# A change to a kernel

A Trainium2 kernel in raw Bass. Each change is traced through the code before it is run; then its result is given, and at the end why.

## The inputs

The reference program's inputs, by name, type and shape:

~~~text
x: float32 [8, 56, 256]
ctx_2048: float32 [8, 1500, 256]
mask_BxS2_bk0: bool [8, 1500]
L0_ffn_router_w: float32 [8, 256]
L0_ffn_down_w: float32 [8, 16, 256]
L0_ffn_up_w: float32 [8, 256, 16]
L1_ffn_router_w: float32 [16, 256]
L1_ffn_w_gate: float32 [16, 256, 176]
L1_ffn_w_up: float32 [16, 256, 176]
L1_ffn_w_down: float32 [16, 176, 256]
L1_ffn_sh_gate: float32 [256, 704]
L1_ffn_sh_up: float32 [256, 704]
L1_ffn_sh_down: float32 [704, 256]
L1_ffn_sh_gate_w: float32 [256, 1]
L2_xattn_Wq: float32 [256, 256]
L2_xattn_bq: float32 [256]
L2_xattn_Wkv: float32 [256, 512]
L2_xattn_bkv: float32 [512]
L2_xattn_Wp: float32 [256, 256]
L2_xattn_bp: float32 [256]
L2_ffn_router_w: float32 [8, 256]
L2_ffn_w1: float32 [8, 256, 64]
L2_ffn_w2: float32 [8, 64, 256]
L2_ffn_w3: float32 [8, 256, 64]
L3_xattn_wq: float32 [256, 2048]
L3_xattn_wk: float32 [256, 512]
L3_xattn_wv: float32 [256, 512]
L3_xattn_wo: float32 [2048, 256]
L3_xattn_wk_ctx: float32 [256, 512]
L3_xattn_wv_ctx: float32 [256, 512]
L3_xattn_q_norm_w: float32 [128]
L3_xattn_k_norm_w: float32 [128]
L3_ffn_gate_w: float32 [256, 16]
L3_ffn_w1: float32 [16, 256, 128]
L3_ffn_w2: float32 [16, 128, 256]
L3_ffn_w3: float32 [16, 256, 128]
L3_ffn_ws1: float32 [256, 256]
L3_ffn_ws2: float32 [256, 256]
L3_ffn_ws3: float32 [256, 256]
~~~

## The kernel

This version passes the check below. Parts that the changes do not touch are left out, as marked.

~~~python
from contextlib import ExitStack
import numpy as np
import concourse.bass as bass
from concourse import mybir
F32 = mybir.dt.float32
F32R = mybir.dt.float32r
BF16 = mybir.dt.bfloat16
FP16 = mybir.dt.float16
U8 = mybir.dt.uint8
U16 = mybir.dt.uint16
ALU = mybir.AluOpType
ACT = mybir.ActivationFunctionType
# ... lines 13 to 17 left out
NT = B * SLOT // 128
TOK = NT * 128
# ... lines 20 to 28 left out
        self.sem, self.base = sem, 0
    def at(self, n):
        return self.base + n
# ... lines 32 to 35 left out
        self.sem, self.n = sem, 0
# ... lines 37 to 44 left out
        core.signals[name] = Signal(core.ctx.enter_context(core.nc.semaphore(name)))
    return core.signals[name]
def open_core(nc, ctx, dram):
    core = Core()
    core.nc, core.ctx, core.dram, core.signals = nc, ctx, dram, {}
    def sb(name, shape, dt):
        return ctx.enter_context(nc.sbuf_tensor(name, shape, dt))
    core.x = sb("x_tok", [128, NT, D], F32)
    core.hn = sb("h_tok", [128, NT, D], F32)
    core.hT = sb("h_dim", [128, KC, TOK], F32)
    core.ident = sb("ident", [128, 128], F32)
    core.ident_b = sb("ident_b", [128, 128], BF16)
    core.halfneg = sb("halfneg", [128, 32], F32)
    core.pick = sb("pick", [128, 2], F32)
    core.dve = Chain(ctx.enter_context(nc.semaphore("dve_step")))
    core.act = Chain(ctx.enter_context(nc.semaphore("act_step")))
    core.pool = Chain(ctx.enter_context(nc.semaphore("pool_step")))
    return core
def stage_start(core):
# ... lines 64 to 66 left out
    with nc.Block() as block:
# ... lines 68 to 82 left out
        def _(dve):
# ... lines 84 to 86 left out
            dve.tensor_copy(core.ident_b[:, :], core.ident[:, :]).then_inc(zeroed.sem, 1)
    loaded.close(16 * (B + 2))
    zeroed.close(3)
def stage_norm(core):
# ... lines 91 to 93 left out
    with ExitStack() as st:
# ... lines 95 to 98 left out
        ps = st.enter_context(nc.psum_tensor(f"ln_ps{normed.base}", [128, KC, TOK], F32))
# ... lines 100 to 135 left out
    sig = {n: signal(core, n) for n in (
        "ctx_loaded", "ctxT_loaded", "mask_loaded", "mask_ready", "ma_scored", "ma_max", "ma_exp",
        "ma_turned", "ma_probs_dve", "ma_probs_act", "ma_read", "ma_added")}
# ... lines 139 to 233 left out
                    for c in range(4 * r, 4 * r + 4):
                        last = pe.transpose(ps[0:CH, t % 2, r, (c % 4) * 128:(c % 4 + 1) * 128],
                                            probs[:, t % 2, c * CH:(c + 1) * CH], core.ident[:, :])
                    last.then_inc(sig["ma_turned"].sem, 1)
                for j in range(2):
                    b = 2 * t + j
                    pe.wait_ge(core.cN_loaded[b % 4].sem, core.cN_loaded[b % 4].at(16 * (b // 4 + 1)))
                if t >= 2:
                    pe.wait_ge(sig["ma_added"].sem, sig["ma_added"].at(t - 1))
                for c in range(NCH):
                    if c == 0:
                        pe.wait_ge(sig["ma_probs_dve"].sem, sig["ma_probs_dve"].at(2 * t + 1))
                    if c == 4:
                        pe.wait_ge(sig["ma_probs_act"].sem, sig["ma_probs_act"].at(t + 1))
                    if c == 8:
                        pe.wait_ge(sig["ma_probs_dve"].sem, sig["ma_probs_dve"].at(2 * t + 2))
                    for j in range(2):
                        b = 2 * t + j
                        last = pe.matmul(po[SLOT * j:SLOT * (j + 1), t % 2, 0:D],
                                         probsT[:, c, SLOT * j:SLOT * (j + 1)], cN[:, b % 4, c, :],
                                         start=(c == 0), stop=(c == NCH - 1))
                last.then_inc(sig["ma_read"].sem, 1)
    sig["mask_loaded"].close(32); sig["mask_ready"].close(2)
    for n, k in (("ma_scored", NT), ("ma_max", NT), ("ma_exp", NT), ("ma_turned", NB * NT), ("ma_probs_dve", 2 * NT),
                 ("ma_probs_act", NT), ("ma_read", NT), ("ma_added", NT)):
        sig[n].close(k)
    for s in core.cN_loaded:
        s.close(32)
def spread(ap, axis, n):
    ap = ap.unsqueeze(axis)
    shape = list(ap.shape)
    shape[axis] = n
    return ap.broadcast_to(shape)
def split3(core, dve, parts, value, rest):
    core.dve.link(dve, dve.tensor_copy(parts[0], value))
    core.dve.link(dve, dve.tensor_tensor(rest, value, parts[0], ALU.subtract))
    core.dve.link(dve, dve.tensor_copy(parts[1], rest))
    core.dve.link(dve, dve.tensor_tensor(rest, rest, parts[1], ALU.subtract))
    core.dve.link(dve, dve.tensor_copy(parts[2], rest))
def stage_experts(core, tag, experts, top, chunks, gated, weighing, low=False, shared=None):
    nc, dram = core.nc, core.dram
    E = experts
    ER = E + (shared == "sigmoid")
    G = E + (shared is not None)
    WID = (2 * KC * 128 if gated else KC * 128) + D
    RING = 4
    names = ("ex_logits", "ex_shift", "ex_exp", "ex_parts", "ex_gatesT", "ex_gates", "ex_consts",
             "ex_cast", "ex_hi", "ex_lo", "ex_h_hi", "ex_hidden", "ex_silu", "ex_used", "ex_act", "ex_down", "ex_router_loaded")
    sig = {n: signal(core, n) for n in names}
    wsig = [signal(core, f"ex_weights_loaded{j}") for j in range(RING)]
    with ExitStack() as st:
        def sb(name, shape, dt):
            return st.enter_context(nc.sbuf_tensor(tag + name, shape, dt))
        rw = sb("rw", [128, KC, ER], F32)
        tri = sb("tri", [128, E, E], F32)
        lg = sb("lg", [128, NT, ER], F32)
        mx = sb("mx", [128, NT], F32)
        sh = sb("sh", [128, NT, ER], F32)
        es = sb("es", [128, NT, E], F32)
        es1 = sb("es1", [128, NT, 1], F32)
        over = sb("over", [128, NT, E, E], F32)
        same = sb("same", [128, NT, E, E], F32)
        rank = sb("rank", [128, NT, E], F32)
        norm = sb("norm", [128, NT], F32)
        gates = sb("gates", [128, NT, G], F32)
        rest = sb("rest", [128, NT, G], F32)
        parts = sb("parts", [128, NT, 3, G], BF16)
        gT = sb("gT", [3 * G, TOK], BF16)
        w = sb("w", [128, RING, WID], F32)
        rep = sb("rep", [3 * G, RING, 128], BF16)
        sg = sb("sg", [128, 2, B * S], F32)
        hid = sb("hid", [128, 2, B * S], BF16 if low else F32)
        a = sb("a", [128, 2, TOK], F32)
        HID = WID - D
        if not low:
            hTp = sb("hTp", [128, 2, KC, TOK], F32R)
            wp = sb("wp", [128, 2, 2, HID], F32R)
        if low:
            hTb = sb("hTb", [128, KC, TOK], BF16)
            wb = sb("wb", [128, 2, 2 * KC * 128 + D], BF16)
# ... lines 314 to 321 stand in the diff
        @block.sync
        def _(sp):
            sp.dma_start(rw[:, :, :], dram[tag + "router"]).then_inc(sig["ex_router_loaded"].sem, 16)
            sp.dma_start(tri[:, :, :], dram[f"tri{E}"]).then_inc(sig["ex_router_loaded"].sem, 16)
            for c in range(chunks):
                if c >= RING:
                    sp.wait_ge(sig["ex_down"].sem, sig["ex_down"].at(c - RING + 1))
                load = wsig[c % RING]
                sp.dma_start(w[:, c % RING, :], dram[tag + "w"][c]).then_inc(load.sem, 16)
                sp.dma_start(rep[:, c % RING, :].bitcast(U16), dram[tag + "rep"][:, c * 128:(c + 1) * 128]).then_inc(load.sem, 16)
        def loaded(eng, c):
            eng.wait_ge(wsig[c % RING].sem, wsig[c % RING].at(32 * (c // RING + 1)))
        @block.vector
        def _(dve):
            link = lambda ins: core.dve.link(dve, ins)
            if low:
                dve.tensor_copy(hTb[:, :, :], core.hT[:, :, :]).then_inc(sig["ex_consts"].sem, 1)
            def w_lo(c):
                if low or c >= chunks:
                    return
                dve.wait_ge(sig["ex_hi"].sem, sig["ex_hi"].at(c + 1))
                dve.tensor_tensor(wp[:, c % 2, 1, :], w[:, c % RING, 0:HID], wp[:, c % 2, 0, :], ALU.subtract)\
                   .then_inc(sig["ex_lo"].sem, 1)
            dve.memset(a[:, :, :], 0.0).then_inc(sig["ex_consts"].sem, 1)
            if not low:
                dve.wait_ge(sig["ex_h_hi"].sem, sig["ex_h_hi"].at(1))
                dve.tensor_tensor(hTp[:, 1, :, :], core.hT[:, :, :], hTp[:, 0, :, :], ALU.subtract)\
                   .then_inc(sig["ex_consts"].sem, 1)
                w_lo(0)
                w_lo(1)
            dve.wait_ge(sig["ex_logits"].sem, sig["ex_logits"].at(1))
            link(dve.tensor_copy(lg[:, :, :], logits))
            link(dve.tensor_reduce(mx[:, :], lg[:, :, 0:E], AX.X, ALU.max))
            if shared == "sigmoid":
                dve.tensor_scalar(sh[:, :, E:ER], lg[:, :, E:ER], -1.0, None, ALU.mult)\
                   .then_inc(sig["ex_shift"].sem, 1)
            dve.tensor_tensor(sh[:, :, 0:E], lg[:, :, 0:E], spread(mx[:, :], 2, E), ALU.subtract)\
               .then_inc(sig["ex_shift"].sem, 1)
            dve.wait_ge(sig["ex_router_loaded"].sem, sig["ex_router_loaded"].at(32))
            mine, other = spread(lg[:, :, 0:E], 3, E), spread(lg[:, :, 0:E], 2, E)
            dve_over = dve.tensor_tensor(over[:, :, :, :], other, mine, ALU.is_gt)
            link(dve_over)
            link(dve.tensor_tensor(same[:, :, :, :], other, mine, ALU.is_equal))
            link(dve.tensor_tensor(same[:, :, :, :], same[:, :, :, :], spread(tri[:, :, :], 1, NT), ALU.mult))
            link(dve.tensor_tensor(over[:, :, :, :], over[:, :, :, :], same[:, :, :, :], ALU.add))
            link(dve.tensor_reduce(rank[:, :, :], over[:, :, :, :], AX.X, ALU.add))
            link(dve.tensor_scalar(rank[:, :, :], rank[:, :, :], float(top), None, ALU.is_lt))
            dve.wait_ge(sig["ex_exp"].sem, sig["ex_exp"].at(1 + (shared == "sigmoid")))
            if weighing == "chosen":
                link(dve.tensor_tensor(es[:, :, :], es[:, :, :], rank[:, :, :], ALU.mult))
            link(dve.tensor_reduce(norm[:, :], es[:, :, :], AX.X, ALU.add))
            link(dve.reciprocal(norm[:, :], norm[:, :]))
            link(dve.tensor_tensor(gates[:, :, 0:E], es[:, :, :], spread(norm[:, :], 2, E), ALU.mult))
            if weighing != "chosen":
                link(dve.tensor_tensor(gates[:, :, 0:E], gates[:, :, 0:E], rank[:, :, :], ALU.mult))
            if weighing == "renormed":
                link(dve.tensor_reduce(norm[:, :], gates[:, :, 0:E], AX.X, ALU.add))
                link(dve.tensor_scalar(norm[:, :], norm[:, :], 1e-9, None, ALU.max))
                link(dve.reciprocal(norm[:, :], norm[:, :]))
                link(dve.tensor_tensor(gates[:, :, 0:E], gates[:, :, 0:E], spread(norm[:, :], 2, E), ALU.mult))
            if shared == "sigmoid":
                link(dve.tensor_scalar(es1[:, :, :], es1[:, :, :], 1.0, None, ALU.add))
                link(dve.reciprocal(gates[:, :, E:G], es1[:, :, :]))
            elif shared == "one":
                link(dve.memset(gates[:, :, E:G], 1.0))
            split3(core, dve, [parts[:, :, n, :] for n in range(3)], gates[:, :, :], rest[:, :, :])
            dve.tensor_copy(rest[:, :, :], gates[:, :, :]).then_inc(sig["ex_parts"].sem, 1)
            dve.wait_ge(sig["ex_gatesT"].sem, sig["ex_gatesT"].at(1))
            dve.tensor_copy(gT[:, :], gps).then_inc(sig["ex_gates"].sem, 1)
            for c in range(chunks):
                if low:
                    loaded(dve, c)
                    if c >= 2:
                        dve.wait_ge(sig["ex_down"].sem, sig["ex_down"].at(c - 1))
                    link(dve.tensor_copy(wb[:, c % 2, :], w[:, c % RING, :]))
                    dve.tensor_copy(wd[:, c % 2, :], wb[:, c % 2, WID - D:WID]).then_inc(sig["ex_cast"].sem, 1)
                dve.wait_ge(sig["ex_silu"].sem, sig["ex_silu"].at(c + 1))
                if gated:
                    link(dve.tensor_tensor(hid[:, c % 2, :], sg[:, c % 2, :], psw[:, c % 2, 1, 0:B * S], ALU.mult))
                if c >= 2:
                    dve.wait_ge(sig["ex_down"].sem, sig["ex_down"].at(c - 1))
                src = hid if gated else sg
                dve.tensor_tensor(tok(a[:, c % 2, :]), src[:, c % 2, :].rearrange("p (b s) -> p b s", s=S),
                                  psw[:, c % 2, 2, 0:B * S].rearrange("p (b s) -> p b s", s=S),
                                  ALU.mult).then_inc(sig["ex_act"].sem, 1)
                w_lo(c + 2)
            dve.wait_ge(sig["ex_down"].sem, sig["ex_down"].at(chunks))
            dve.tensor_tensor(core.x[:, :, :], psy[:, :, :], core.x[:, :, :], ALU.add).then_inc(sig["ex_used"].sem, 1)
        @block.scalar
        def _(act):
            def w_hi(c):
                if low or c >= chunks:
                    return
                loaded(act, c)
                act.activation(wp[:, c % 2, 0, :], w[:, c % RING, 0:HID], ACT.Copy).then_inc(sig["ex_hi"].sem, 1)
            if not low:
                act.activation(hTp[:, 0, :, :], core.hT[:, :, :], ACT.Copy).then_inc(sig["ex_h_hi"].sem, 1)
                w_hi(0)
                w_hi(1)
            act.wait_ge(sig["ex_shift"].sem, sig["ex_shift"].at(1 + (shared == "sigmoid")))
            act.activation(es[:, :, :], sh[:, :, 0:E], ACT.Exp).then_inc(sig["ex_exp"].sem, 1)
            if shared == "sigmoid":
                act.activation(es1[:, :, :], sh[:, :, E:ER], ACT.Exp).then_inc(sig["ex_exp"].sem, 1)
            for c in range(chunks):
                act.wait_ge(sig["ex_hidden"].sem, sig["ex_hidden"].at(c + 1))
                if c >= 2:
                    act.wait_ge(sig["ex_act"].sem, sig["ex_act"].at(c - 1))
                act.activation(sg[:, c % 2, :], psw[:, c % 2, 0, 0:B * S], ACT.Silu).then_inc(sig["ex_silu"].sem, 1)
                w_hi(c + 2)
        @block.tensor
        def _(pe):
            pe.wait_ge(sig["ex_router_loaded"].sem, sig["ex_router_loaded"].at(32))
            for t in range(NT):
                for k in range(KC):
# ... lines 436 to 451 stand in the diff
                    pe.wait_ge(sig["ex_cast"].sem, sig["ex_cast"].at(c + 1))
                else:
                    pe.wait_ge(sig["ex_lo"].sem, sig["ex_lo"].at(c + 1))
                for n in range(2 if gated else 1):
                    passes = [(k, x, y) for k in range(KC) for x, y in (PASSES[:1] if low else PASSES)]
                    for k, x, y in passes:
                        at = (n * KC + k) * 128
# ... lines 459 to 466 stand in the diff
                for t in range(NT):
# ... lines 468 to 477 stand in the diff
                 ("ex_gates", 1), ("ex_consts", 2), ("ex_hi", chunks * (not low)), ("ex_lo", chunks * (not low)),
                 ("ex_h_hi", 1 - low), ("ex_cast", chunks * low), ("ex_hidden", chunks),
                 ("ex_silu", chunks), ("ex_used", 1), ("ex_act", chunks), ("ex_down", chunks),
                 ("ex_router_loaded", 32)):
        sig[n].close(k)
    for j in range(RING):
        wsig[j].close(32 * len(range(j, chunks, RING)))
EXPERTS = {
    "L0": (8, 2, 16, 0), "L1": (16, 4, 176, 704), "L2": (8, 2, 64, 0), "L3": (16, 4, 128, 256)}
def chunks_of(tag):
    e, _, i, s = EXPERTS[tag]
    return -(-(e * i + s) // 128)
H2 = 16
HD2 = D // H2
KEYS = B * M
QC = 4
TQ = B * S
INV127 = 1.0 / 127.0
NC2 = KEYS // CH
HALFK = KEYS // 2
SEG = 500
UN = HALFK // SEG
PART = 3 * HD2
ROWS = PART + 2
KBUF, QBUF = 3, 4
RING = 20
QUADS = NC2 // 4
TILES = 7
GPH = NC2 // 2
SLOTS = (0, 1, 2)
COLS = 2 * UN
AHEAD = 9
BEHIND = 3
VPART = 4
TURNS = "ABAPABABAPABAABAPABABAPABAABAPABABAPABA"
def stage_keys(core):
    nc, dram = core.nc, core.dram
    NG = KEYS // (QC * CH)
    names = ("lin_w", "lin_bias", "made", "copied", "kv_quantised", "turned", "kv_hi", "kv_lo", "kv_v_read",
             "kv_c_hi", "kv_c_lo", "kv_scaled", "kv_rounded")
    sig = {n: signal(core, n) for n in names}
    stored_v = [signal(core, f"v_stored{j}") for j in range(2)]
    stored_k = [signal(core, f"k_stored{j}") for j in range(2)]
    minus_stored = signal(core, "stored_once")
    with ExitStack() as st:
        sb = lambda n, s, d: st.enter_context(nc.sbuf_tensor("kv_" + n, s, d))
        w = sb("w", [128, KC, 2 * D], F32)
        bias = sb("bias", [3, 2 * D], F32)
        b_h = sb("b_h", [3, 2 * D], BF16)
        b_3 = sb("b_3", [128, 2 * D], F32R)
        ones = sb("ones", [128, 128], F32R)
        wp = sb("wp", [128, 2, KC, 2 * D], F32R)
        cp = sb("cp", [128, 2, 2, KC, QC * CH], F32R)
        kv = sb("kv", [CH, 2, QC, 2 * D], F32)
        am = sb("am", [CH, QC * H2], F32)
        sc = sb("sc", [CH, 2, QC * H2], F32)
        rs = sb("rs", [CH, 2, QC * H2], F32)
        k16 = sb("k16", [CH, 2, QC * D], FP16)
        kq = sb("kq", [CH, 2, QC * D], F32)
        kT = sb("kT", [128, 2, 2, KC, QC * CH], F32R)
        va = sb("va", [CH, D], F32)
        minus = sb("minus", [2, HALFK // 10], F32)
        ps = st.enter_context(nc.psum_tensor("kv_ps", [128, 2, 512], F32))
        pt = st.enter_context(nc.psum_tensor("kv_pt", [128, 2, KC, 512], F32))
        queries = Queries(core, st)
        block = st.enter_context(nc.Block())
        heads = lambda ap: ap.rearrange("p (n d) -> p n d", d=HD2)
        def store_k(sp, q):
            sp.wait_ge(sig["kv_lo"].sem, sig["kv_lo"].at(q + 1))
            if q >= 2:
                sp.wait_ge(stored_k[q % 2].sem, stored_k[q % 2].at(64 * (q // 2)))
            n = QC // 2 * CH
            for p in range(2):
                for h in range(KC):
                    sp.dma_start(dram["k_parts"][p, :, h * 128:(h + 1) * 128, q * n:(q + 1) * n].rearrange("a r n -> r a n"),
                                 kT[:, q % 2, p, h, :].rearrange("r (a n) -> r a n", a=2).bitcast(F32))\
                      .then_inc(stored_k[q % 2].sem, 16)
        def keys_hi(act, q):
            act.wait_ge(sig["turned"].sem, sig["turned"].at(q + 1))
            if q >= 2:
# ... lines 558 to 740 left out
    at = SLOT * (h % 2)
# ... lines 742 to 746 left out
class Queries:
    def __init__(self, core, st):
        self.core = core
        nc = core.nc
        names = ("q_w", "q_bias", "q_made", "q_ready", "q_turned", "q_copied", "q_stored")
        self.sig = {n: signal(core, n) for n in names}
# ... lines 753 to 765 left out
        core, sig = self.core, self.sig
# ... lines 767 to 769 left out
        core, sig = self.core, self.sig
# ... lines 771 to 777 left out
        core, sig = self.core, self.sig
# ... lines 779 to 782 left out
        core, sig = self.core, self.sig
# ... lines 784 to 791 left out
        core, sig, q = self.core, self.sig, self.q
# ... lines 793 to 803 left out
    def turned(self, pe):
        core, sig = self.core, self.sig
        pe.wait_ge(sig["q_ready"].sem, sig["q_ready"].at(1))
        for k in range(KC):
            for t in range(NT):
                last = pe.transpose(self.ps[:, k * TOK + t * 128:k * TOK + (t + 1) * 128],
# ... lines 810 to 812 left out
        sig = self.sig
# ... lines 814 to 837 left out
    sem = {n: core.ctx.enter_context(nc.semaphore(n)) for n in names}
# ... lines 839 to 1168 left out
    sig = {n: signal(core, n) for n in names}
# ... lines 1170 to 1300 left out
def stage_grouped_attention(core):
# ... lines 1302 to 1306 left out
    sem = {n: core.ctx.enter_context(nc.semaphore(n)) for n in names}
    scale = HDG ** -0.5
    with ExitStack() as st:
# ... lines 1310 to 1394 left out
        def _(pe):
# ... lines 1396 to 1465 left out
            def products(b, k, chunks):
                m = UNITS * b + 2 * k + 2
                if chunks[0] == 0:
# ... lines 1469 to 1472 left out
                for c in chunks:
# ... lines 1474 to 1476 left out
                if chunks[-1] == NCH:
# ... lines 1478 to 1683 left out
    sig = {n: signal(core, n) for n in ("lin_w", "made", "gi_out")}
# ... lines 1685 to 1720 left out
def build(nc, dram):
    with ExitStack() as ctx:
        core = open_core(nc, ctx, dram)
        core.cT_loaded = [ctx.enter_context(nc.semaphore(f"ctxT_loaded{j}")) for j in range(NT)]
        core.cN_loaded = [Signal(ctx.enter_context(nc.semaphore(f"ctx_loaded{j}"))) for j in range(4)]
# ... lines 1726 to 1747 left out
        def layer5(core):
            stage_norm(core)
            stage_experts(core, "L2", 8, 2, chunks_of("L2"), True, "chosen", low=True)
        with ExitStack() as low:
            core.vmax = low.enter_context(nc.sbuf_tensor("vmax", [128, D], F32))
# ... lines 1753 to 1759 left out
            core.qop = low.enter_context(nc.sbuf_tensor("q_operand", [128, QBUF, TOK], F32R))
            core.kop = low.enter_context(nc.sbuf_tensor("k_operand", [128, KBUF, HALFK], F32R))
            core.kload = [ctx.enter_context(nc.semaphore(f"keys_loaded{j}")) for j in range(2 * KBUF)]
            core.qload = [ctx.enter_context(nc.semaphore(f"queries_loaded{j}")) for j in range(QBUF)]
            core.wp = low.enter_context(nc.sbuf_tensor("p_w", [128, KC, D], F32))
            core.bp = low.enter_context(nc.sbuf_tensor("p_bias", [3, D], F32))
            core.bp_h = low.enter_context(nc.sbuf_tensor("p_b_h", [3, D], BF16))
            core.bp_3 = low.enter_context(nc.sbuf_tensor("p_b_3", [3, D], BF16))
            core.ones_p = low.enter_context(nc.sbuf_tensor("p_ones", [3, 128], BF16))
            core.oT = low.enter_context(nc.sbuf_tensor("p_oT", [128, KC, TOK], F32))
            layer4(core)
        late, late_w = ExitStack(), ExitStack()
        core.qT = late.enter_context(nc.sbuf_tensor("q_heads", [128, B, HG, S], F32))
        core.kT = late.enter_context(nc.sbuf_tensor("own_keys", [128, B, KG, S], F32))
        core.wq, core.wk, core.wv = (late_w.enter_context(nc.sbuf_tensor("L3_" + n, [128, KC, m], F32))
                                     for n, m in (("wq", QW), ("wk", KW), ("wv", KW)))
# ... lines 1776 to 1794 left out
def layouts(i):
# ... lines 1796 to 1803 left out
    def pack(tag, hidden, down):
        n = chunks_of(tag) * 128
        e, _, per, sh = EXPERTS[tag]
        wide = [np.concatenate([h, np.zeros((D, n - h.shape[1]), np.float32)], 1) for h in hidden]
# ... lines 1808 to 1867 left out
~~~

## The check

Each version is built for the chip and then run in the instruction-level simulator with its race detector on. The run must end, and the outputs must be finite and agree with the reference within bounds. A version can fail by a data race, a semaphore race, a deadlock, NaN or inf, wrong values, a read of memory that it has not written, or a refusal by the build. The simulator fills memory that was never written with NaN and refuses most reads of bytes that still belong to an earlier tile.

## Change 1, to the kernel above

~~~diff
--- before.py
+++ after.py
@@ -314,8 +314,8 @@
             wd = sb("wd", [128, 2, D], F32)
         psw = st.enter_context(nc.psum_tensor(tag + "psw", [128, 2, 3, 512], F32))
         psy = st.enter_context(nc.psum_tensor(tag + "psy", [128, NT, D], F32))
-        logits = psw[:, 0, 0, 0:NT * ER].rearrange("p (t e) -> p t e", t=NT)
-        gps = psw[0:3 * G, 1, 0, 0:TOK // 2].bitcast(BF16)
+        logits = psw[:, 0, 2, 0:NT * ER].rearrange("p (t e) -> p t e", t=NT)
+        gps = psw[0:3 * G, 1, 2, 0:TOK // 2].bitcast(BF16)
         block = st.enter_context(nc.Block())
         def tok(ap):
             return ap.rearrange("p (b s) -> p b s", s=SLOT)[:, :, 0:S]
@@ -436,16 +436,8 @@
                     last = pe.matmul(logits[:, t, :], core.hT[:, k, t * 128:(t + 1) * 128], rw[:, k, :],
                                      start=(k == 0), stop=(k == KC - 1))
             last.then_inc(sig["ex_logits"].sem, 1)
-            pe.wait_ge(sig["ex_parts"].sem, sig["ex_parts"].at(1))
-            for t in range(NT):
-                last = pe.transpose(gps[:, t * 128:(t + 1) * 128],
-                                    parts[:, t, :, :].rearrange("p n g -> p (n g)"), core.ident_b[:, :])
-            last.then_inc(sig["ex_gatesT"].sem, 1)
-            pe.wait_ge(sig["ex_consts"].sem, sig["ex_consts"].at(2))
-            def hidden(c):
+            def hidden_of(c):
                 loaded(pe, c)
-                if c == 0:
-                    pe.wait_ge(sig["ex_gates"].sem, sig["ex_gates"].at(1))
                 if c >= 2:
                     pe.wait_ge(sig["ex_act"].sem, sig["ex_act"].at(c - 1))
                 if low:
@@ -459,8 +451,21 @@
                         wt, hT = (wb[:, c % 2, :], hTb) if low else (wp[:, c % 2, x, :], hTp[:, y, :, :])
                         pe.matmul(psw[:, c % 2, n, 0:B * S], wt[:, at:at + 128], tok(hT[:, k, :]),
                                   start=((k, x, y) == passes[0]), stop=((k, x, y) == passes[-1]))
+            def gates_of(c):
+                if c == 0:
+                    pe.wait_ge(sig["ex_gates"].sem, sig["ex_gates"].at(1))
                 pe.matmul(psw[:, c % 2, 2, 0:B * S], rep[:, c % RING, :], tok(gT[:, :]),
                           start=True, stop=True).then_inc(sig["ex_hidden"].sem, 1)
+            for c in range(min(2, chunks)):
+                hidden_of(c)
+            pe.wait_ge(sig["ex_parts"].sem, sig["ex_parts"].at(1))
+            for t in range(NT):
+                last = pe.transpose(gps[:, t * 128:(t + 1) * 128],
+                                    parts[:, t, :, :].rearrange("p n g -> p (n g)"), core.ident_b[:, :])
+            last.then_inc(sig["ex_gatesT"].sem, 1)
+            pe.wait_ge(sig["ex_consts"].sem, sig["ex_consts"].at(2))
+            for c in range(min(2, chunks)):
+                gates_of(c)
             def down(c):
                 pe.wait_ge(sig["ex_act"].sem, sig["ex_act"].at(c + 1))
                 wt = wd[:, c % 2, :] if low else w[:, c % RING, WID - D:WID]
@@ -468,10 +473,10 @@
                     last = pe.matmul(psy[:, t, :], a[:, c % 2, t * 128:(t + 1) * 128], wt,
                                      start=(c == 0 and t % 2 == 0), stop=(c == chunks - 1), skip_group_check=True)
                 last.then_inc(sig["ex_down"].sem, 1)
-            hidden(0)
             for c in range(chunks):
-                if c + 1 < chunks:
-                    hidden(c + 1)
+                if 2 <= c + 1 < chunks:
+                    hidden_of(c + 1)
+                    gates_of(c + 1)
                 down(c)
     two = 1 + (shared == "sigmoid")
     for n, k in (("ex_logits", 1), ("ex_shift", two), ("ex_exp", two), ("ex_parts", 1), ("ex_gatesT", 1),
~~~

### Trace

1. The diff, hunk by hunk.
 - Hunk 1: `logits` moves from `psw[:, 0, 0, ...]` to `psw[:, 0, 2, ...]`, and `gps` from `psw[0:3 * G, 1, 0, ...]` to `psw[0:3 * G, 1, 2, ...]`. PSUM banks only.
 - Hunk 2: on PE, the wait on `ex_parts`, the transposes, the increment of `ex_gatesT` and the wait on `ex_consts` leave their place ahead of the hidden products. `hidden` becomes `hidden_of`, without the `ex_gates` wait.
 - Hunk 3: `gates_of(c)` takes the `ex_gates` wait and the `rep` x `gT` matmul that increments `ex_hidden`. The new PE order is `hidden_of` for chunks 0 and 1, transposes, `ex_consts` wait, `gates_of` for 0 and 1.
 - Hunk 4: `hidden(0)` goes away; the loop issues `hidden_of(c + 1)` and `gates_of(c + 1)` only for `2 <= c + 1 < chunks`, then `down(c)`.
 - The vector, scalar and sync blocks are not altered.

2. Banks. `psw` is `[128, 2, 3, 512]` F32, so each (buffer, plane) pair takes 2048 bytes, one bank. Logits now take bank (0,2) and the transposes bank (1,2). The early products write (0,0), (1,0) and, if gated, (0,1), (1,1). Does an early matmul's start flag touch logits that DVE is still copying? The Trainium skill's PSUM page gives the zero region as the bank holding the output, so it does not. `gates_of(0)` overwrites (0,2) only after `ex_gates`, which DVE raises after the linked logits copy and after `dve.tensor_copy(gT[:, :], gps)`. That same wait covers `gates_of(1)` on (1,2), since it follows on the PE queue. The bank move closes.

3. Non-low layers, first trips. `hidden_of(0)` waits for its load and for `ex_lo` at 1; `hidden_of(1)` waits for `ex_lo` at 2. Can those be raised before the transposes? DVE runs, before its logits wait, `dve.wait_ge(sig["ex_h_hi"].sem, ...)`, the subtract into `hTp[:, 1]`, `w_lo(0)` and `w_lo(1)`. ACT runs `ex_h_hi`, `w_hi(0)` and `w_hi(1)` before its `ex_shift` wait. Neither needs a PE result, and SP loads chunks 0 to 3 with no `ex_down` wait. So PE gets both counts.

4. Still non-low: `ex_consts` at 2 is now waited for after the early products, although it counted the write of `hTp[:, 1, :, :]`. Who orders that write ahead of PE's read? The subtract comes before `w_lo(0)` on DVE, and `w_lo(0)` raises the `ex_lo` that PE waits for. The Trainium skill's VectorE page describes a start-to-start pipeline drain but warns that it is no visibility fence for a read on the same engine; the read here is PE's, behind a later DVE instruction's completion. The FIFO queue favours order, and the kernel already treats two unlinked completions on DVE as ordered, since `ex_lo` at 1 must mean `w_lo(0)` and not `w_lo(1)`. A strict reading of the warning leaves this a possible race, not a certain one. `hTp[:, 0]` is covered through DVE's wait on `ex_h_hi`.

5. Non-low, later trips. L0 has 128/128 = 1 chunk: `min(2, 1)` gives one `hidden_of`, one `gates_of`, then `down(0)`. L1 has (2816 + 704)/128 = 27.5, so 28 chunks. At c = 0 the loop issues only `down(0)`. At c = 1 it issues `hidden_of(2)`, which waits for `ex_act` at 1, met by DVE's c = 0 product. ACT's `w_hi(2)` follows its wait on `ex_hidden` at 1, raised by `gates_of(0)` after the products of chunk 0 read `wp[:, 0]`. At c = 26 chunk 27 is issued; at c = 27 only `down(27)`. `ex_hidden` totals 28, as `close` states.

6. The low layer: `stage_experts(core, "L2", 8, 2, chunks_of("L2"), True, "chosen", low=True)`, with 8 * 64 / 128 = 4 chunks. In `hidden_of(0)` PE now reaches `pe.wait_ge(sig["ex_cast"].sem, sig["ex_cast"].at(c + 1))`, a wait for 1, ahead of the transposes. Who raises `ex_cast`? Only `dve.tensor_copy(wd[:, c % 2, :], wb[:, c % 2, WID - D:WID]).then_inc(sig["ex_cast"].sem, 1)`, inside DVE's `for c in range(chunks)` loop.

7. What stands ahead of that loop on DVE? `dve.wait_ge(sig["ex_gatesT"].sem, sig["ex_gatesT"].at(1))` and then the copy of `gps` into `gT`. Is there an earlier cast? With `low`, `w_lo` returns at once, and the early DVE part holds only the `hTb` copy and the `a` memset, both counted on `ex_consts`. So the first cast stands behind `ex_gatesT` at 1.

8. Who raises `ex_gatesT`? Only `last.then_inc(sig["ex_gatesT"].sem, 1)` after PE's transposes, now placed after `hidden_of(0)` and `hidden_of(1)`. By hand: PE finishes the logits, raises `ex_logits`, passes the chunk 0 load and stops at `ex_cast` 0 < 1. DVE computes the gates, raises `ex_parts` and stops at `ex_gatesT` 0 < 1. PE's instruction stream cannot go past its own wait to the transposes, and DVE's cannot go past its wait to the cast. Each waits for the other.

9. Can a leftover count break the cycle? The `at` offsets come from `self.base + n`, and `close` is called with each stage's counts, so earlier totals lie in the base: `ex_cast` closes by `chunks * low`, `ex_gatesT` by 1. Neither stage-local count can be met by an older stage. In the earlier order the transposes came first, so DVE could pass `ex_gatesT` and reach the cast; that order is what the hunk removes. ACT stops at `ex_hidden` at 1, which stands behind PE; SP finishes its four loads. No engine breaks the cycle.

10. Weighing. The bank move closes and the non-low layers most likely run. The `hTp[:, 1]` ordering is at most a possible race in a non-low layer. The low layer "L2" stops on every schedule: PE at `ex_cast`, DVE at `ex_gatesT`. The call of `layer5` is among the left-out lines, but its definition stands in `build`. The forecast is a deadlock in that layer.

Verdict before the run: it deadlocks (chance of passing: 3 in 100).

### Result

The version deadlocked.

~~~text
DeadlockException: Deadlock detected!
simulate(): machine quiescent with 24 timeline(s) still parked — deadlock:
  core 0 I-20587: parked on SemWait { wait: SyncWait { sync_type: semaphore, id: 134, ant_name: Some("ex_gatesT"), wait_mode: sem_ge_imm, wait_value: Some(3), wait_reg: None }, receive_overhead_ns: 7 }
  core 0 I-20631: parked on SemWait { wait: SyncWait { sync_type: semaphore, id: 141, ant_name: Some("ex_hidden"), wait_mode: sem_ge_imm, wait_value: Some(30), wait_reg: None }, receive_overhead_ns: 8 }
[cut]
~~~

## Trying a fix

Steps 6 to 9 found this in L2: `ex_gatesT` 3 is DVE's wait (base 2), `ex_hidden` 30 ACT's (base 1 + 28); PE's `ex_cast` wait is likely cut. A repair that keeps all early products must cast chunks 0 and 1 earlier, and should restore step 4's `ex_consts` ordering ahead of the products.

~~~diff
--- before.py
+++ after.py
@@ -343,5 +343,15 @@
                 dve.tensor_tensor(wp[:, c % 2, 1, :], w[:, c % RING, 0:HID], wp[:, c % 2, 0, :], ALU.subtract)\
                    .then_inc(sig["ex_lo"].sem, 1)
+            def cast(c):
+                if not low or c >= chunks:
+                    return
+                loaded(dve, c)
+                if c >= 2:
+                    dve.wait_ge(sig["ex_down"].sem, sig["ex_down"].at(c - 1))
+                link(dve.tensor_copy(wb[:, c % 2, :], w[:, c % RING, :]))
+                dve.tensor_copy(wd[:, c % 2, :], wb[:, c % 2, WID - D:WID]).then_inc(sig["ex_cast"].sem, 1)
             dve.memset(a[:, :, :], 0.0).then_inc(sig["ex_consts"].sem, 1)
+            cast(0)
+            cast(1)
             if not low:
                 dve.wait_ge(sig["ex_h_hi"].sem, sig["ex_h_hi"].at(1))
@@ -390,10 +400,6 @@
             dve.tensor_copy(gT[:, :], gps).then_inc(sig["ex_gates"].sem, 1)
             for c in range(chunks):
-                if low:
-                    loaded(dve, c)
-                    if c >= 2:
-                        dve.wait_ge(sig["ex_down"].sem, sig["ex_down"].at(c - 1))
-                    link(dve.tensor_copy(wb[:, c % 2, :], w[:, c % RING, :]))
-                    dve.tensor_copy(wd[:, c % 2, :], wb[:, c % 2, WID - D:WID]).then_inc(sig["ex_cast"].sem, 1)
+                if c >= 2:
+                    cast(c)
                 dve.wait_ge(sig["ex_silu"].sem, sig["ex_silu"].at(c + 1))
                 if gated:
@@ -457,4 +463,5 @@
                 pe.matmul(psw[:, c % 2, 2, 0:B * S], rep[:, c % RING, :], tok(gT[:, :]),
                           start=True, stop=True).then_inc(sig["ex_hidden"].sem, 1)
+            pe.wait_ge(sig["ex_consts"].sem, sig["ex_consts"].at(2))
             for c in range(min(2, chunks)):
                 hidden_of(c)
@@ -464,5 +471,4 @@
                                     parts[:, t, :, :].rearrange("p n g -> p (n g)"), core.ident_b[:, :])
             last.then_inc(sig["ex_gatesT"].sem, 1)
-            pe.wait_ge(sig["ex_consts"].sem, sig["ex_consts"].at(2))
             for c in range(min(2, chunks)):
                 gates_of(c)
~~~

DVE now raises `ex_cast` to 2 before it waits for any PE result, so PE reaches the transposes. The total stays 4, and chunks 2 and 3 keep their `ex_down` waits. Both `ex_consts` increments also precede DVE's logits wait, so the earlier PE wait closes no cycle and covers `hTb` and `hTp[:, 1]`. No memory is added. The remaining risk is a fault in L2 or a later layer that the deadlock hid. Chance of passing: 88 in 100.

The patched version passed the check.

The pass confirms that hoisting `cast(0)` and `cast(1)` ends the deadlock, and no hidden fault appeared; the patched version was not run on a chip. The fault is cured and all early products stay. In L2, DVE now waits for the loads of chunks 0 and 1 and casts both before its `ex_logits` wait, so the gate work now stands behind those loads and casts. The moved `ex_consts` wait was not tested alone and is not proven necessary.

## Why change 1 failed

The rule comes from the code: a wait placed ahead of the work its own producer needs never ends. Before the change, PE's transposes stood ahead of `pe.wait_ge(sig["ex_cast"].sem, ...)`, so DVE could pass its own handshake and reach the first cast. A chip would hang too: the waits are unsatisfiable in the code, and the Trainium skill's page on hangs names that as a usual cause.

The trace in hindsight. The forecast was right. Steps 6 to 8 decided it, and they hold. Step 9 rested on the body of `close`, which is left out; the message's wait values confirm that bases carry the earlier totals, and they agree with step 5's 1 and 28 chunks. That L2's stage was reached settles that L0 and L1 did not deadlock. The possible race of step 4 was never reported. The patched version puts the `ex_consts` wait ahead of the first products, which orders the write of `hTp[:, 1]`, and in the low layer that of `hTb`, by a counted wait; how a chip treats the earlier order was not run.

To carry over. When a change hoists work on one engine above a handshake, trace every mode flag of the shared code: for each wait in the hoisted part, check that its producer does not wait, directly or through other engines, for something the hoisting engine now issues later.
